# A change to a kernel

A Trainium2 kernel in Tile. Each change is traced through the code before it is run; then its result is given, and at the end why.

## The inputs

The reference program's inputs, by name, type and shape:

~~~text
x: float32 [2, 2048, 512]
ctx_1024: float32 [2, 128, 512]
mask_BxSxS2_ik1: int32 [2, 2048, 128]
L0_xattn_Wq: float32 [512, 1024]
L0_xattn_bq: float32 [1024]
L0_xattn_Wk: float32 [512, 1024]
L0_xattn_bk: float32 [1024]
L0_xattn_Wv: float32 [512, 1024]
L0_xattn_bv: float32 [1024]
L0_xattn_Wo: float32 [1024, 512]
L0_xattn_bo: float32 [512]
L0_xattn_gamma: float32 [512]
L0_xattn_beta: float32 [512]
L1_xattn_Wq: float32 [512, 512]
L1_xattn_Wk: float32 [512, 512]
L1_xattn_Wv: float32 [512, 512]
L1_xattn_Wo: float32 [512, 512]
L1_xattn_bo: float32 [512]
L1_xattn_ln_gamma: float32 [512]
L1_xattn_ln_beta: float32 [512]
~~~

## The kernel

This version passes the check below.

~~~python
import math
from contextlib import ExitStack
import concourse.bass as bass
import concourse.tile as tile
from concourse import mybir
from concourse.masks import make_identity
from concourse._compat import with_exitstack
F32 = mybir.dt.float32
AF = mybir.ActivationFunctionType
ALU = mybir.AluOpType
AX = mybir.AxisListType
PSUM = bass.MemoryType.PSUM
DRAM = bass.MemoryType.DRAM
P = 128
TB = 512
NQ = TB // P
EPS_LN = 1e-5
EPS_SM = 1e-15
LAG = 2
@with_exitstack
def two_cross_attentions(
    ctx: ExitStack,
    tc: tile.TileContext,
    x: bass.AP,
    xT: bass.AP,
    cT: bass.AP,
    maskT: bass.AP,
    wq0: bass.AP,
    bq0: bass.AP,
    wk0: bass.AP,
    bk0: bass.AP,
    wv0: bass.AP,
    bv0: bass.AP,
    wo0: bass.AP,
    bo0: bass.AP,
    g0: bass.AP,
    b0: bass.AP,
    g0c: bass.AP,
    b0c: bass.AP,
    wq1: bass.AP,
    wk1: bass.AP,
    wv1: bass.AP,
    wo1: bass.AP,
    bo1: bass.AP,
    g1: bass.AP,
    b1: bass.AP,
    out: bass.AP,
):
    nc = tc.nc
    B, S, D = x.shape
    K = maskT.shape[1]
    E = wq0.shape[1]
    H = 16
    DK = E // H
    HD = D // H
    assert K == P and DK == 64 and HD == 32
    ND = D // P
    NE = E // P
    NG = H // 4
    SPB = S // TB
    NB = B * SPB
    scaling = 1.0 / math.sqrt(HD)
    def where(t):
        return t // SPB, (t % SPB) * TB
    E_ = mybir.EngineType
    ctx.enter_context(
        tc.manual_schedule(engines={E_.PE, E_.Activation, E_.DVE, E_.Pool, E_.SP})
    )
    const = ctx.enter_context(tc.tile_pool(name="const", bufs=1))
    xs = ctx.enter_context(tc.tile_pool(name="xs", bufs=2))
    dram = ctx.enter_context(tc.tile_pool(name="dram", bufs=1, space=DRAM))
    p_sc = ctx.enter_context(tc.tile_pool(name="p_sc", bufs=1, space=PSUM))
    p_mm = ctx.enter_context(tc.tile_pool(name="p_mm", bufs=2, space=PSUM))
    p_av = ctx.enter_context(tc.tile_pool(name="p_av", bufs=2, space=PSUM))
    def sc_tiles(name, shape):
        return [p_sc.tile([P, *shape], F32, tag=f"sc{n}", name=f"{name}_{n}") for n in range(2)]
    def mm_tile(name):
        return p_mm.tile([P, TB], F32, tag="mm", name=name)
    def av_tile(name):
        return p_av.tile([P, TB], F32, tag="av", name=name)
    ident = const.tile([P, P], F32, tag="ident", name="ident")
    make_identity(nc, ident)
    mhalf = const.tile([P, 1], F32, tag="mhalf", name="mhalf")
    nc.vector.memset(mhalf, -0.5)
    ones = const.tile([P, 32], F32, tag="ones", name="ones")
    nc.vector.memset(ones, 1.0)
    idle = mm_tile("idle")
    for _ in range(6):
        nc.tensor.matmul(idle[:, :P], ident, ident, start=True, stop=True)
    one_row = const.tile([4, P], F32, tag="one_row", name="one_row")
    nc.vector.memset(one_row, 1.0)
    sel = const.tile([P, NG, K], F32, tag="sel", name="sel")
    for g in range(NG):
        for r in range(4):
            rows = slice(32 * r, 32 * (r + 1))
            nc.vector.tensor_scalar(
                sel[rows, g, :], ident[rows, 32 * r + g : 32 * r + g + 1].to_broadcast([32, K]),
                -1.0, None, ALU.mult,
            )
    rel = const.tile([P, 1], F32, tag="rel", name="rel")
    ncs = const.tile([P, NB * NE], F32, tag="ncs", name="ncs")
    k1 = const.tile([P, NG, B * K], F32, tag="k1", name="k1")
    v1 = const.tile([P, B, D], F32, tag="v1", name="v1")
    wide = const.tile([P, 2 * ND, TB], F32, tag="wide", name="wq0")
    wq0s = wide.rearrange("p c m -> p (c m)").rearrange("p (c m) -> p c m", c=ND)
    def chunks(w):
        return w.rearrange("(c p) m -> p c m", p=P)
    def columns(pool, v, name, queue=nc.sync):
        sb = pool.tile(list(v.shape), F32, tag=name, name=name)
        queue.dma_start(sb, v)
        return sb
    def row(pool, v, name):
        sb = pool.tile([P, v.shape[1]], F32, tag=name, name=name)
        nc.sync.dma_start(sb, v.partition_broadcast(P).rearrange("p o m -> p (o m)"))
        return sb
    u_dram = {
        (t, g): dram.tile([P, 2 * TB], F32, tag=f"u_{t}_{g}", name=f"u_{t}_{g}")
        for t in range(NB)
        for g in range(NG)
    }
    top_dram = {
        (t, g): dram.tile([P, 2], F32, tag=f"top_{t}_{g}", name=f"top_{t}_{g}")
        for t in range(NB)
        for g in range(NG)
    }
    rows_dram = [dram.tile([2 * NG, 4, TB], F32, tag=f"rows_{t}", name=f"rows_{t}") for t in range(NB)]
    halves = [range(0, NB // 2), range(NB // 2, NB)]
    den_dram = [
        dram.tile([len(h) * H, TB], F32, tag=f"den_{n}", name=f"den_{n}") for n, h in enumerate(halves)
    ]
    r_dram = [
        dram.tile([len(h) * H, TB], F32, tag=f"r_{n}", name=f"r_{n}") for n, h in enumerate(halves)
    ]
    def den_rows(of, t, g):
        r0 = (t % (NB // 2)) * H + 4 * g
        return of[t // (NB // 2)][r0 : r0 + 4, :]
    fours = ctx.enter_context(tc.tile_pool(name="fours", bufs=4))
    big = ctx.enter_context(tc.tile_pool(name="big", bufs=4))
    eight = ctx.enter_context(tc.tile_pool(name="eight", bufs=8))
    four = ctx.enter_context(tc.tile_pool(name="four", bufs=4))
    uTs, rs, zs, ys, open0 = {}, {}, {}, {}, {}
    def fetch_u(t, g):
        u = big.tile([P, 2, TB], F32, tag="big", name=f"uT_{t}_{g}")
        nc.sync.dma_start(u.rearrange("p j q -> p (j q)"), u_dram[t, g])
        uTs[t, g] = u
    def fetch_r(t, g):
        r = four.tile([P, TB], F32, tag="q", name=f"r_{t}_{g}")
        nc.sync.dma_start(r, den_rows(r_dram, t, g).unsqueeze(1).to_broadcast([4, 32, TB]))
        rs[t, g] = r
    def normalise(t, g):
        u, r = uTs[t, g], rs.pop((t, g))
        nc.gpsimd.tensor_tensor(u, u, r.unsqueeze(1).to_broadcast([P, 2, TB]), ALU.mult)
    def load_residual(t, i):
        b, q0 = where(t)
        z = eight.tile([P, D], F32, tag="z", name=f"z_{t}_{i}")
        nc.sync.dma_start(z, x[b, q0 + i * P : q0 + (i + 1) * P, :])
        zs[t, i] = z
    def residual(t, i):
        nc.gpsimd.tensor_tensor(zs[t, i], zs[t, i], bo0s, ALU.add)
    all_sums = {}
    def sums0(n, pool, tag, bufs):
        all_sums[n] = pool.tile([P, TB], F32, tag=tag, bufs=bufs, name=f"sums0_{n}")
        nc.sync.dma_start(all_sums[n][n * P // 2 : (n + 1) * P // 2, :], den_dram[n])
    def reciprocals0(n):
        rows = slice(n * P // 2, (n + 1) * P // 2)
        sums = all_sums[n][rows, :]
        nc.vector.tensor_scalar(sums, sums, rel[rows, :], None, ALU.add)
        nc.vector.reciprocal(sums, sums)
        nc.sync.dma_start(r_dram[n], sums)
    with tc.tile_pool(name="w1", bufs=1) as w1, tc.tile_pool(name="a2", bufs=2) as a2, tc.tile_pool(
        name="a3", bufs=3
    ) as a3, tc.tile_pool(name="a4", bufs=4) as a4:
        cTs = w1.tile([P, ND, B * K], F32, tag="cT", name="cT")
        first = w1.tile([P, 2 * ND, TB], F32, tag="first", name="wk0")
        wk0s = first.rearrange("p c m -> p (c m)").rearrange("p (c m) -> p c m", c=ND)
        W = 2 * P
        for c in (slice(0, 2), slice(2, 4)):
            nc.scalar.dma_start(cTs[:, c, :], chunks(cT)[:, c, :])
            nc.sync.dma_start(wk0s[:, c, :P], chunks(wk0)[:, c, :P])
        nc.sync.dma_start(wk0s[:, :, P : 2 * P], chunks(wk0)[:, :, P : 2 * P])
        nc.sync.dma_start(wk0s[:, :, 2 * P : 4 * P], chunks(wk0)[:, :, 2 * P : 4 * P])
        bk0s = columns(w1, bk0, "bk0", nc.scalar)
        bq0s = columns(w1, bq0, "bq0", nc.scalar)
        def load_x(t):
            b, q0 = where(t)
            xt = xs.tile([P, ND, TB], F32, tag="xt", name=f"xt_{t}")
            nc.sync.dma_start(xt, xT[b, :, q0 : q0 + TB].rearrange("(c p) q -> p c q", p=P))
            return xt
        def load_mask(t):
            b, q0 = where(t)
            m = a4.tile([P, TB], F32, tag="mask", name=f"mask_{t}")
            nc.gpsimd.dma_start(m, maskT[b, :, q0 : q0 + TB])
            return m
        masks = {0: load_mask(0)}
        xts = {0: load_x(0)}
        wv0s = []
        for n in range(E // W):
            at = slice(n * W, (n + 1) * W)
            if n == 2:
                for c in range(ND):
                    w = big.tile([P, 2, TB], F32, tag="big", name=f"wv0_{c}")
                    wv0s.append(w.rearrange("p n q -> p (n q)"))
                    nc.sync.dma_start(wv0s[c], wv0[c * P : (c + 1) * P, :])
                bv0s = row(w1, bv0, "bv0")
            if n > 1:
                nc.sync.dma_start(wk0s[:, :, at], chunks(wk0)[:, :, at])
            nc.sync.dma_start(wq0s[:, :, at], chunks(wq0)[:, :, at])
        k0 = w1.tile([P, NE, B * K], F32, tag="k0", name="k0")
        v0 = w1.tile([P, B, E], F32, tag="v0", name="v0")
        def keys0(e):
            ps = mm_tile(f"psk0_{e}")
            for c in range(ND):
                nc.tensor.matmul(
                    ps[:, : B * K], wk0s[:, c, e * P : (e + 1) * P], cTs[:, c, :],
                    start=(c == 0), stop=(c == ND - 1),
                )
            nc.scalar.activation(
                k0[:, e, :], ps[:, : B * K], AF.Identity, bias=bk0s[:, e : e + 1]
            )
        def values0(b, n):
            ps = mm_tile(f"psv0_{b}_{n}")
            at = slice(n * TB, (n + 1) * TB)
            for c in range(ND):
                nc.tensor.matmul(
                    ps, cTs[:, c, b * K : (b + 1) * K], wv0s[c][:, at],
                    start=(c == 0), stop=(c == ND - 1),
                )
            nc.vector.tensor_tensor(v0[:, b, at], ps, bv0s[:, at], ALU.add)
        def queries0(t, e):
            ps = mm_tile(f"psq0_{t}_{e}")
            for c in range(ND):
                nc.tensor.matmul(
                    ps, wq0s[:, c, e * P : (e + 1) * P], xts[t][:, c, :],
                    start=(c == 0), stop=(c == ND - 1),
                )
            q = four.tile([P, TB], F32, tag="q", name=f"q0_{t}_{e}")
            nc.scalar.activation(q, ps, AF.Identity, bias=bq0s[:, e : e + 1])
            return q
        tops0, probs0 = {}, {}
        last4 = w1.tile([P, 4], F32, tag="last4", name="last4")
        order = [(t, g) for t in range(NB) for g in range(NG)]
        def scores0(t, g, qs):
            b, _ = where(t)
            st = sc_tiles(f"st_{t}_{g}", [2, TB])
            for n, q in enumerate(qs):
                for j in range(2):
                    rows = slice(j * DK, (j + 1) * DK)
                    nc.tensor.matmul(
                        st[n][:, j, :], k0[rows, 2 * g + n, b * K : (b + 1) * K], q[rows, :],
                        start=True, stop=True,
                    )
            pair = fours.tile([P, 2, 2, TB], F32, tag="p1", name=f"sm_{t}_{g}")
            n0 = 2 * (order.index((t, g)) - len(order) + 2)
            if n0 >= 0:
                top = last4[:, n0 : n0 + 2]
            else:
                top = a2.tile([P, 2], F32, tag="top", name=f"top_{t}_{g}")
            for n in range(2):
                sm = pair[:, n]
                nc.vector.tensor_tensor_reduce(
                    out=sm, in0=st[n], in1=masks[t].unsqueeze(1).to_broadcast([P, 2, TB]),
                    scale=1.0, scalar=-3.4028234e38, op0=ALU.mult, op1=ALU.max,
                    accum_out=top[:, n : n + 1],
                )
                probs0[t, 2 * g + n] = sm
            if n0 >= 0:
                return
            nc.sync.dma_start(top_dram[t, g], top)
            every = a2.tile([P, 2 * P], F32, tag="every", name=f"every_{t}_{g}")
            flat = top_dram[t, g].rearrange("p n -> (p n)").unsqueeze(0)
            nc.sync.dma_start(every, flat.to_broadcast([P, 2 * P]))
            tops0[t, g] = every
        def exponentials0(t, g):
            i = t * NE + 2 * g
            if (t, g) in tops0:
                top = a2.tile([P, 2], F32, tag="whole", name=f"whole_{t}_{g}")
                every = tops0.pop((t, g)).rearrange("p (q n) -> p n q", n=2)
                nc.vector.tensor_reduce(top, every, AX.X, ALU.max)
                nc.vector.tensor_scalar_mul(ncs[:, i : i + 2], top, -1.0)
            for n in range(2):
                s = probs0[t, 2 * g + n]
                nc.scalar.activation(s, s, AF.Exp, bias=ncs[:, i + n : i + n + 1])
                nc.gpsimd.tensor_tensor(
                    s, s, masks[t].unsqueeze(1).to_broadcast([P, 2, TB]), ALU.mult
                )
        def attend0(t, g):
            b, _ = where(t)
            p = [probs0[t, 2 * g + j // 2][:, j % 2, :] for j in range(4)]
            ps = av_tile(f"den0_{t}_{g}")
            for j in range(4):
                nc.tensor.matmul(ps[32 * j : 32 * (j + 1), :], ones, p[j], start=True, stop=True)
            den = a4.tile([P, TB], F32, tag="den", name=f"dens0_{t}_{g}")
            nc.scalar.copy(den, ps)
            u = a3.tile([P, 2, TB], F32, tag="u", name=f"u0_{t}_{g}")
            for half in range(2):
                ps = av_tile(f"psu0_{t}_{g}_{half}")
                for j in range(4):
                    d = (4 * g + j) * DK + half * 32
                    nc.tensor.matmul(
                        ps[32 * j : 32 * (j + 1), :], v0[:, b, d : d + 32], p[j],
                        start=True, stop=True,
                    )
                nc.scalar.copy(u[:, half, :], ps)
            nc.sync.dma_start(
                den_rows(den_dram, t, g), den.rearrange("(j n) q -> j n q", n=32)[:, 0, :]
            )
            nc.sync.dma_start(u_dram[t, g], u.rearrange("p j q -> p (j q)"))
        bo0s, g0s, b0s = row(const, bo0, "bo0"), row(const, g0, "g0"), row(const, b0, "b0")
        bo1s, g1s, b1s = row(w1, bo1, "bo1"), row(const, g1, "g1"), row(const, b1, "b1")
        b0cs = columns(const, b0c, "b0c")
        g0cs = columns(const, g0c, "g0c")
        wo0s = []
        def load_wo0(n):
            w = xs.tile([P, ND, TB], F32, tag="xt", name=f"wo0_{n}")
            nc.sync.dma_start(w, chunks(wo0)[:, n * ND : (n + 1) * ND, :])
            return w
        for j, (t, g) in enumerate(order):
            if g == 0 and t + 1 < NB:
                xts[t + 1] = load_x(t + 1)
                masks[t + 1] = load_mask(t + 1)
            if t == 0 and g != 1:
                for e in range(4) if g == 0 else (2 * g, 2 * g + 1):
                    keys0(e)
            if j in (1, 9):
                for n in range(E // TB):
                    values0(j // 9, n)
            if j == 4:
                w = w1.tile([P, 2 * ND, TB], F32, tag="first", name="wkv1")
                wk1s, wv1s = w[:, :ND, :], w[:, ND:, :]
                nc.sync.dma_start(wk1s, chunks(wk1))
                nc.sync.dma_start(wv1s, chunks(wv1))
            if j == 24:
                sums0(0, w1, "sums0", 1)
            if 24 < j < 29:
                fetch_u(0, j - 25)
            if j == 29:
                wo0s.append(load_wo0(0))
            if j == 5:
                nc.gpsimd.tensor_tensor(b0s, b0s, bo1s, ALU.add)
            qs = [queries0(t, 2 * g), queries0(t, 2 * g + 1)]
            if LAG <= j < len(order) - LAG:
                attend0(*order[j - LAG])
            if 1 <= j < len(order) - 1:
                exponentials0(*order[j - 1])
            scores0(t, g, qs)
        wq1s, wo1s = wide[:, :ND, :], wide[:, ND:, :]
        wo0s.append(load_wo0(1))
        def values1(b):
            ps = mm_tile(f"psv1_{b}")
            for c in range(ND):
                nc.tensor.matmul(
                    ps, cTs[:, c, b * K : (b + 1) * K], wv1s[:, c, :],
                    start=(c == 0), stop=(c == ND - 1),
                )
            nc.scalar.copy(v1[:, b, :], ps)
        def keys1(g):
            ps = mm_tile(f"psk1_{g}")
            for c in range(ND):
                nc.tensor.matmul(
                    ps[:, : B * K], wk1s[:, c, g * P : (g + 1) * P], cTs[:, c, :],
                    start=(c == 0), stop=(c == ND - 1),
                )
            nc.scalar.copy(k1[:, g, :], ps[:, : B * K])
        two_ncs = w1.tile([P, NB * NE, 2], F32, tag="two_ncs", name="two_ncs")
        nM = w1.tile([P, 1], F32, tag="nM", name="nM")
        for i in range(NQ):
            load_residual(0, i)
        attend0(*order[-4])
        residual(0, 0)
        tr = av_tile("trtop")
        nc.tensor.transpose(tr[:4, :P], last4, ident)
        last = w1.tile([4, 1], F32, tag="last", name="last")
        nc.vector.tensor_reduce(last, tr[:4, :P], AX.X, ALU.max)
        diag = w1.tile([4, 4], F32, tag="diag", name="diag")
        nc.vector.tensor_scalar(diag, ident[:4, :4], last, -1.0, ALU.mult, ALU.mult)
        keys1(0)
        ps = av_tile("whole")
        nc.tensor.matmul(ps[:, :4], one_row, diag, start=True, stop=True)
        nc.vector.tensor_copy(ncs[:, NB * NE - 4 :], ps[:, :4])
        nc.vector.tensor_copy(two_ncs, ncs.unsqueeze(2).to_broadcast([P, NB * NE, 2]))
        nc.vector.tensor_reduce(nM, ncs, AX.X, ALU.min)
        exponentials0(*order[-2])
        keys1(1)
        trc = av_tile("trc")
        nc.tensor.transpose(trc[:, :P], two_ncs.rearrange("p i j -> p (i j)"), ident)
        nc.vector.tensor_scalar(rel, trc[:, 0:1], nM, 80.0, ALU.subtract, ALU.min)
        nc.scalar.activation(rel, rel, AF.Exp)
        nc.vector.tensor_scalar_mul(rel, rel, EPS_SM)
        attend0(*order[-3])
        exponentials0(*order[-1])
        reciprocals0(0)
        for g in range(NG):
            fetch_r(0, g)
            normalise(0, g)
        keys1(2)
        keys1(3)
        nc.sync.dma_start(wq1s, chunks(wq1))
        residual(0, 1)
        values1(0)
        attend0(*order[-2])
        values1(1)
        attend0(*order[-1])
        residual(0, 2)
        residual(0, 3)
    two = ctx.enter_context(tc.tile_pool(name="two", bufs=2))
    three = ctx.enter_context(tc.tile_pool(name="three", bufs=3))
    one = ctx.enter_context(tc.tile_pool(name="one", bufs=1))
    late = ctx.enter_context(tc.tile_pool(name="late", bufs=12))
    small = ctx.enter_context(tc.tile_pool(name="small", bufs=8))
    def statistics(z, name, scaled=True):
        bn = small.tile([P, 6], F32, tag="bn", name=f"bn{name}")
        nc.vector.bn_stats(bn, z)
        mv = small.tile([P, 2], F32, tag="mv", name=f"mv{name}")
        nc.vector.bn_aggr(mv, bn)
        rstd = small.tile([P, 1], F32, tag="rstd", name=f"rstd{name}")
        nc.vector.tensor_scalar_add(rstd, mv[:, 1:2], EPS_LN)
        nc.gpsimd.tensor_tensor(rstd, rstd, mhalf, ALU.pow)
        if not scaled:
            return rstd, mv[:, 0:1]
        shift = small.tile([P, 1], F32, tag="shift", name=f"shift{name}")
        nc.vector.tensor_scalar_mul(shift, mv[:, 0:1], -1.0)
        nc.gpsimd.tensor_tensor(shift, shift, rstd, ALU.mult)
        return rstd, shift
    def project0(t, i, half):
        if half == 0:
            open0[t, i] = (av_tile if t == 0 and i < 2 else mm_tile)(f"pso0_{t}_{i}")
        ps = open0[t, i]
        for n in range(4 * half, 4 * half + 4):
            nc.tensor.matmul(
                ps, uTs[t, n // 2][:, n % 2, i * P : (i + 1) * P], wo0s[half][:, n % 4, :],
                start=(n == 0), stop=(n == NE - 1),
            )
    def rest0(t, i):
        z = zs[t, i]
        nc.vector.tensor_tensor(z, open0.pop((t, i)), z, ALU.add)
    def moments0(t, i):
        z = zs[t, i]
        zs[t, i] = z, statistics(z, f"0_{t}_{i}")
    def norm0(t, i):
        z, (rstd, shift) = zs[t, i]
        nc.scalar.activation(z, z, AF.Identity, bias=shift, scale=rstd)
        y = late.tile([P, D], F32, tag="y", name=f"y_{t}_{i}")
        nc.gpsimd.tensor_tensor(y, z, g0s, ALU.mult)
        nc.gpsimd.tensor_tensor(y, y, b0s, ALU.add)
        zs[t, i], ys[t, i] = z, y
    yTs, q1s = {}, {}
    def turn(t, half=None):
        if half in (None, 0):
            yTs[t] = one.tile([P, ND, TB], F32, tag="yT", name=f"yT_{t}")
        rows = range(NQ) if half is None else range(2 * half, 2 * half + 2)
        at = slice(rows[0] * P, (rows[-1] + 1) * P)
        for c in range(ND):
            tr = (mm_tile if c % 2 else av_tile)(f"tr_{t}_{c}_{half}")
            for i in rows:
                z = zs[t, i]
                nc.tensor.transpose(tr[:, i * P : (i + 1) * P], z[:, c * P : (c + 1) * P], ident)
            if (half == 1 and c % 2) or (half is None and c == ND - 1):
                nc.vector.tensor_scalar(
                    yTs[t][:, c, at], tr[:, at], g0cs[:, c : c + 1], b0cs[:, c : c + 1],
                    ALU.mult, ALU.add,
                )
            else:
                nc.scalar.activation(
                    yTs[t][:, c, at], tr[:, at], AF.Identity,
                    bias=b0cs[:, c : c + 1], scale=g0cs[:, c : c + 1],
                )
    def queries1(t, g, half=None):
        if g == 0 and half in (None, 0):
            q1s[t] = two.tile([P, NG, TB], F32, tag="q1", name=f"q1_{t}")
        at = slice(0, TB) if half is None else slice(half * TB // 2, (half + 1) * TB // 2)
        ps = mm_tile(f"psq1_{t}_{g}_{half}")
        for c in range(ND):
            nc.tensor.matmul(
                ps[:, at], wq1s[:, c, g * P : (g + 1) * P], yTs[t][:, c, at],
                start=(c == 0), stop=(c == ND - 1),
            )
        nc.scalar.copy(q1s[t][:, g, at], ps[:, at])
    def maxima(t, g):
        b, _ = where(t)
        ps = sc_tiles(f"mx_{t}_{g}", [2, NQ, K])
        for i in range(NQ):
            for r in range(4):
                rows = slice(32 * r, 32 * (r + 1))
                nc.tensor.matmul(
                    ps[r // 2][:, r % 2, i, :], q1s[t][rows, g, i * P : (i + 1) * P],
                    k1[rows, g, b * K : (b + 1) * K], start=True, stop=True,
                )
        to = tops[t % 2].rearrange("p i (r n) -> p r i n", n=32)[:, :, :, g : g + 1]
        to = to.rearrange("p r i o -> p r (i o)")
        nc.vector.tensor_reduce(to[:, 2:], ps[1], AX.X, ALU.max)
        if t == NB - 1:
            nc.vector.tensor_reduce(to[:, :2], ps[0], AX.X, ALU.max)
            return
        e = fours.tile([P, 4, NQ, K], F32, tag="p1", name=f"e_{t}_{g}")
        less = three.tile([P, 2, NQ], F32, tag="less", name=f"less_{t}_{g}")
        nc.vector.tensor_scalar_mul(less, to[:, 2:, :], -scaling)
        for r in range(2, 4):
            for i in range(NQ):
                nc.scalar.activation(
                    e[:, r, i, :], ps[1][:, r - 2, i, :], AF.Exp, bias=less[:, r - 2, i : i + 1],
                    scale=scaling,
                )
        nc.vector.tensor_reduce(to[:, :2], ps[0], AX.X, ALU.max)
        nc.vector.tensor_tensor(
            e[:, :2], ps[0], to[:, :2, :].unsqueeze(3).to_broadcast([P, 2, NQ, K]), ALU.subtract
        )
        nc.scalar.activation(e[:, :2], e[:, :2], AF.Exp, scale=scaling)
        open_x[t, g] = e
    def sums1(t, g):
        to = sums[t % 2].rearrange("p i r n -> p r i n")[:, :, :, g : g + 1]
        nc.vector.tensor_reduce(
            to.rearrange("p r i o -> p r (i o)"), open_x.pop((t, g)), AX.X, ALU.add
        )
    tTs, probs1, open_x = {}, {}, {}
    def shares1(t):
        share = tops[t % 2].rearrange("p i (r n) -> p i r n", n=32)[:, :, :, NG : 2 * NG]
        nc.vector.reciprocal(share, sums[t % 2])
    def turn_maxima(t):
        tr = av_tile(f"trm_{t}")
        for i in range(NQ):
            nc.tensor.transpose(tr[:, i * P : (i + 1) * P], tops[t % 2][:, i, :], ident)
        tT = two.tile([P, TB], F32, tag="tT", name=f"tT_{t}")
        nc.vector.tensor_copy(tT, tr)
        tTs[t] = tT
        if t == NB - 1:
            return
        for r in range(4):
            nc.sync.dma_start(rows_dram[t][:, r, :], tT[32 * r : 32 * r + 2 * NG, :])
        for g in range(NG):
            p1 = fours.tile([P, 2, 2, TB], F32, tag="p1", name=f"p1_{t}_{g}").rearrange("p a b q -> p (a b) q")
            nc.sync.dma_start(p1, rows_dram[t][g].unsqueeze(0).to_broadcast([P, 4, TB]))
            probs1[t, g] = p1
        for g in range(NG):
            fetch_r1(t, g)
    def fetch_r1(t, g):
        r = three.tile([P, TB], F32, tag="r1", bufs=4, name=f"r1_{t}_{g}")
        nc.sync.dma_start(r, rows_dram[t][NG + g].unsqueeze(1).to_broadcast([4, 32, TB]))
        dens1[t, g] = r
    ctxs, dens1 = {}, {}
    def scores1(t, g):
        b, _ = where(t)
        last = t == NB - 1
        ps = sc_tiles(f"s1_{t}_{g}", [2, TB])
        for r in range(4):
            rows = slice(32 * r, 32 * (r + 1))
            nc.tensor.matmul(
                ps[r // 2][:, r % 2, :], k1[rows, g, b * K : (b + 1) * K], q1s[t][rows, g, :],
                start=True, stop=not last,
            )
        if last:
            for r in range(4):
                rows = slice(32 * r, 32 * (r + 1))
                nc.tensor.matmul(
                    ps[r // 2][:, r % 2, :], sel[rows, g, :], tTs[t][rows, :], start=False, stop=True
                )
            p1 = fours.tile([P, 2, 2, TB], F32, tag="p1", name=f"p1_{t}_{g}")
            p1 = p1.rearrange("p a b q -> p (a b) q")
        else:
            p1 = probs1[t, g]
        for n in range(2):
            at = slice(2 * n, 2 * n + 2)
            if last:
                nc.scalar.activation(p1[:, at], ps[n], AF.Exp, scale=scaling)
            else:
                nc.vector.tensor_tensor(p1[:, at], ps[n], p1[:, at], ALU.subtract)
        probs1[t, g] = p1
    def exponentials1(t, g):
        p1 = probs1[t, g]
        nc.scalar.activation(p1, p1, AF.Exp, scale=scaling)
    def attend1(t, g):
        b, _ = where(t)
        p1 = probs1.pop((t, g))
        if g == 0:
            ctxs[t] = two.tile([P, NG, TB], F32, tag="ctx", name=f"ctx_{t}")
        if t == NB - 1:
            ps = av_tile(f"den1_{t}_{g}")
            for r in range(4):
                nc.tensor.matmul(
                    ps[32 * r : 32 * (r + 1), :], ones, p1[:, r, :], start=True, stop=True
                )
            den = three.tile([P, TB], F32, tag="r1", bufs=4, name=f"dens1_{t}_{g}")
            nc.scalar.copy(den, ps)
            dens1[t, g] = den
        ps = av_tile(f"u1_{t}_{g}")
        for r in range(4):
            h = 4 * g + r
            nc.tensor.matmul(
                ps[32 * r : 32 * (r + 1), :], v1[:, b, h * HD : (h + 1) * HD], p1[:, r, :],
                start=True, stop=True,
            )
        if t == NB - 1:
            nc.scalar.copy(ctxs[t][:, g, :], ps)
            return
        nc.vector.tensor_tensor(ctxs[t][:, g, :], ps, dens1.pop((t, g)), ALU.mult)
    def divide1(t, g):
        den = dens1.pop((t, g))
        nc.vector.reciprocal(den, den)
        nc.vector.tensor_tensor(ctxs[t][:, g, :], ctxs[t][:, g, :], den, ALU.mult)
    open1 = {}
    def project1(t, i, part=None):
        if part != 1:
            open1[t, i] = (av_tile if part == 0 and i > 1 else mm_tile)(f"pso1_{t}_{i}")
        ps = open1[t, i]
        gs = range(NG) if part is None else range(2 * part, 2 * part + 2)
        for g in gs:
            nc.tensor.matmul(
                ps, ctxs[t][:, g, i * P : (i + 1) * P], wo1s[:, g, :],
                start=(g == 0), stop=(g == NG - 1),
            )
    def rest1(t, i):
        y = ys[t, i]
        nc.vector.tensor_tensor(y, open1.pop((t, i)), y, ALU.add)
    def moments1(t, i, scaled=True):
        y = ys[t, i]
        ys[t, i] = y, statistics(y, f"1_{t}_{i}", scaled)
    def whiten1(t, i):
        y, (rstd, shift) = ys[t, i]
        nc.scalar.activation(y, y, AF.Identity, bias=shift, scale=rstd)
    def gamma1(t, i):
        nc.gpsimd.tensor_tensor(ys[t, i][0], ys[t, i][0], g1s, ALU.mult)
    def beta1(t, i):
        nc.gpsimd.tensor_tensor(ys[t, i][0], ys[t, i][0], b1s, ALU.add)
    def norm1(t, i):
        whiten1(t, i)
        gamma1(t, i)
        beta1(t, i)
    def norm1_vector(t, i):
        y, (rstd, mean) = ys[t, i]
        nc.vector.scalar_tensor_tensor(
            out=y, in0=y, scalar=mean, in1=g1s, op0=ALU.subtract, op1=ALU.mult
        )
        nc.vector.scalar_tensor_tensor(out=y, in0=y, scalar=rstd, in1=b1s, op0=ALU.mult, op1=ALU.add)
    def store(t, i):
        b, q0 = where(t)
        nc.sync.dma_start(out[b, q0 + i * P : q0 + (i + 1) * P, :], ys.pop((t, i))[0])
    X, M, S, V, E, Y, O, W = maxima, turn_maxima, scores1, attend1, project1, rest1, norm1, store
    U, G, F, A, D0, J, K0, I = (
        sums1, shares1, load_residual, fetch_r, reciprocals0, rest0, moments0, moments1
    )
    C, P1, L, N, R, Pr, Z, T, Q = divide1, exponentials1, fetch_u, normalise, residual, project0, norm0, turn, queries1
    def steps(t):
        n, f, l = t + 1, t + 2, t - 1
        if n == NB:
            return [
                (X, t, 0), (V, l, 3), (E, l - 1, 2), (Y, l - 1, 2), (I, l - 1, 2), (X, t, 1), (E, l - 1, 3),
                (Y, l - 1, 3), (I, l - 1, 3), (O, l - 1, 2), (X, t, 2), (E, l, 0), (Y, l, 0), (I, l, 0),
                (O, l - 1, 3), (W, l - 1, 2), (X, t, 3), (E, l, 1), (M, t), (Y, l, 1), (I, l, 1), (O, l, 0),
                (W, l - 1, 3), (E, l, 2), (Y, l, 2), (I, l, 2), (O, l, 1), (W, l, 0), (S, t, 0), (E, l, 3),
                (Y, l, 3), (I, l, 3), (O, l, 2), (W, l, 1), (S, t, 1), (V, t, 0), (C, t, 0), (O, l, 3),
                (W, l, 2), (S, t, 2), (V, t, 1), (C, t, 1), (S, t, 3), (V, t, 2), (C, t, 2), (W, l, 3),
                (V, t, 3), (C, t, 3),
            ]
        loads = [(F, f, 0), (F, f, 1), (F, f, 2), (F, f, 3), (A, f, 0), (A, f, 1), (A, f, 2), (A, f, 3)]
        fetches = [(L, f, 0), (L, f, 1), (L, f, 2), (L, f, 3)]
        if t == -1:
            return [
                (Pr, n, 0, 0), *loads, (Pr, n, 1, 0), (Pr, n, 2, 0), (Pr, n, 3, 0), *fetches[:2],
                (Pr, n, 0, 1), (J, n, 0), (K0, n, 0), (R, f, 0), (R, f, 1), (Pr, n, 1, 1), (J, n, 1), (K0, n, 1),
                (Z, n, 0), (Pr, n, 2, 1), (J, n, 2), (K0, n, 2), (Z, n, 1), (N, f, 0), (Pr, n, 3, 1), (J, n, 3),
                (K0, n, 3), *fetches[2:], (T, n, 0), (Z, n, 2), (N, f, 1), (Q, n, 0, 0), (Z, n, 3),
                (Q, n, 1, 0), (Q, n, 2, 0), (Q, n, 3, 0), (T, n, 1), (D0, 1), (N, f, 2), (N, f, 3),
                (Q, n, 0, 1), (Q, n, 1, 1), (Q, n, 2, 1), (Q, n, 3, 1), (X, n, 0), (Pr, f, 0, 0),
                (Pr, f, 0, 1), (U, n, 0), (R, f, 2), (R, f, 3),
            ]
        if t == 0:
            return [
                (X, t, 1), (J, n, 0), (K0, n, 0), *loads, (Pr, n, 1, 0), (Z, n, 0), (Pr, n, 1, 1), (U, t, 1),
                (X, t, 2), (J, n, 1), (K0, n, 1), (Pr, n, 2, 0), (Z, n, 1), (Pr, n, 2, 1), (U, t, 2), (X, t, 3),
                (J, n, 2), (Pr, n, 3, 0), (Pr, n, 3, 1), (J, n, 3), *fetches, (U, t, 3), (G, t),
                (K0, n, 2), (K0, n, 3), (T, n, 0), (Z, n, 2), (Q, n, 0, 0), (M, t), (Z, n, 3), (Q, n, 1, 0),
                (Q, n, 2, 0), (Q, n, 3, 0), (T, n, 1), (N, f, 0), (Q, n, 0, 1), (Q, n, 1, 1), (S, t, 0),
                (P1, t, 0), (N, f, 1), (R, f, 0), (Q, n, 2, 1), (S, t, 1), (P1, t, 1), (V, t, 0), (N, f, 2),
                (Pr, f, 0, 0), (S, t, 2), (P1, t, 2), (V, t, 1), (N, f, 3), (Pr, f, 0, 1), (S, t, 3),
                (P1, t, 3), (V, t, 2), (Q, n, 3, 1), (R, f, 1), (R, f, 2),
            ]
        start = [
            (X, t, 0), (J, n, 0), (K0, n, 0), *loads, *([(V, l, 3)] if t == 1 else []), (Pr, n, 1, 0), (Z, n, 0),
            *([(R, n, 2)] if t > 1 else []), (Pr, n, 1, 1), (U, t, 0), (X, t, 1), (J, n, 1), (K0, n, 1),
            (Pr, n, 2, 0), (Z, n, 1), (R, n, 3), (Pr, n, 2, 1), (U, t, 1), (X, t, 2), (J, n, 2), (K0, n, 2),
            (Pr, n, 3, 0), (Z, n, 2), (Pr, n, 3, 1), (U, t, 2), (J, n, 3), *fetches, (X, t, 3), (K0, n, 3),
            (E, l, 0), (Y, l, 0), (U, t, 3), (G, t), (Z, n, 3), (E, l, 1), (Y, l, 1), (I, l, 0), (I, l, 1),
        ]
        if n == NB - 1:
            return start + [
                (T, n), (M, t), (O, l, 0), (Q, n, 0), (O, l, 1), (Q, n, 1), (S, t, 0), (P1, t, 0),
                (Q, n, 2), (S, t, 1), (P1, t, 1), (V, t, 0), (W, l, 0), (Q, n, 3), (S, t, 2), (P1, t, 2),
                (V, t, 1), (W, l, 1), (S, t, 3), (P1, t, 3), (V, t, 2),
            ]
        return start + [
            (N, f, 0), (E, l, 2), (O, l, 0), (M, t), (Y, l, 2), (I, l, 2), (N, f, 1), (E, l, 3), (Y, l, 3),
            (T, n), (I, l, 3), (O, l, 1), (Q, n, 0), (O, l, 2), (N, f, 2), (S, t, 0), (P1, t, 0), (Q, n, 1),
            (N, f, 3), (S, t, 1), (P1, t, 1), (V, t, 0), (O, l, 3), (R, f, 0), (W, l, 0), (Q, n, 2), (S, t, 2),
            (P1, t, 2), (V, t, 1), (W, l, 1), (Q, n, 3), (S, t, 3), (P1, t, 3), (V, t, 2), (W, l, 2),
            (Pr, f, 0, 0), (V, t, 3), (W, l, 3), (Pr, f, 0, 1), (R, f, 1),
        ]
    def go(steps):
        for step, of, *rest in steps:
            if 0 <= of < NB:
                step(of, *rest)
    tops = [one.tile([P, NQ, P], F32, tag=f"tops{n}", name=f"tops{n}") for n in range(2)]
    for n in range(2):
        nc.gpsimd.memset(tops[n], 0.0)
    sums = [one.tile([P, NQ, 4, NG], F32, tag=f"sums{n}", name=f"sums{n}") for n in range(2)]
    sums0(1, three, "r1", 4)
    for t in range(-1, NB):
        go(steps(t))
        if t == -1:
            nc.sync.dma_start(wo1s, chunks(wo1))
    t = NB - 1
    for i in range(NQ):
        project1(t, i, 0)
    for i in range(NQ):
        project1(t, i, 1)
        if i == 1:
            whiten1(t, 0)
            gamma1(t, 0)
        rest1(t, i)
        moments1(t, i, i == 0)
    beta1(t, 0)
    for i in (0, 3, 1, 2):
        if i:
            norm1_vector(t, i)
        store(t, i)
def kernel(**inputs):
    import numpy as np
    import concourse.bacc as bacc
    from concourse.bass_utils import run_bass_kernel_spmd
    a = {k: np.asarray(v) for k, v in inputs.items()}
    x, cx, mask = a["x"], a["ctx_1024"], a["mask_BxSxS2_ik1"]
    def columns(v):
        return v.reshape(-1, P).T
    wo0 = a["L0_xattn_Wo"]
    laid = {
        "x": x,
        "xT": x.transpose(0, 2, 1),
        "cT": cx.reshape(-1, cx.shape[-1]).T,
        "maskT": mask.transpose(0, 2, 1),
        "wq0": a["L0_xattn_Wq"],
        "bq0": columns(a["L0_xattn_bq"]),
        "wk0": a["L0_xattn_Wk"],
        "bk0": columns(a["L0_xattn_bk"]),
        "wv0": a["L0_xattn_Wv"],
        "bv0": a["L0_xattn_bv"][None],
        "wo0": wo0.reshape(4, 4, 2, 32, -1).transpose(0, 2, 1, 3, 4).reshape(wo0.shape),
        "bo0": a["L0_xattn_bo"][None],
        "g0": a["L0_xattn_gamma"][None],
        "b0": a["L0_xattn_beta"][None],
        "g0c": columns(a["L0_xattn_gamma"]),
        "b0c": columns(a["L0_xattn_beta"]),
        "wq1": a["L1_xattn_Wq"].T,
        "wk1": a["L1_xattn_Wk"].T,
        "wv1": a["L1_xattn_Wv"].T,
        "wo1": a["L1_xattn_Wo"].T,
        "bo1": a["L1_xattn_bo"][None],
        "g1": a["L1_xattn_ln_gamma"][None],
        "b1": a["L1_xattn_ln_beta"][None],
    }
    nc = bacc.Bacc("TRN2", target_bir_lowering=False, num_devices=1)
    arrays, args = {}, []
    for name, v in laid.items():
        v = np.ascontiguousarray(v)
        arrays[f"in_{name}_dram"] = v
        args.append(
            nc.dram_tensor(f"in_{name}_dram", v.shape, mybir.dt.from_np(v.dtype), kind="ExternalInput").ap()
        )
    res = nc.dram_tensor("out_0_dram", x.shape, F32, kind="ExternalOutput").ap()
    with tile.TileContext(nc) as tc:
        two_cross_attentions(tc, *args, res)
    r = run_bass_kernel_spmd(nc, [arrays], core_ids=[0])
    return r.results[0]["out_0_dram"]
~~~

## The check

Each version is built for the chip and then run in the instruction-level simulator with its race detector on. The run must end, and the outputs must be finite and agree with the reference within bounds. A version can fail by a data race, a semaphore race, a deadlock, NaN or inf, wrong values, a read of memory that it has not written, or a refusal by the build. The simulator fills memory that was never written with NaN and refuses most reads of bytes that still belong to an earlier tile. Tile gives a tile its slot at its first write; tiles of one tag take their slots in the order in which the code first writes them, while other ready work may be reordered; a deadlock over slots is found when the kernel is built.

## Change 1, to the kernel above

~~~diff
--- before.py
+++ after.py
@@ -16,7 +16,6 @@
 NQ = TB // P
 EPS_LN = 1e-5
 EPS_SM = 1e-15
-LAG = 2
 @with_exitstack
 def two_cross_attentions(
     ctx: ExitStack,
@@ -67,7 +66,7 @@
         tc.manual_schedule(engines={E_.PE, E_.Activation, E_.DVE, E_.Pool, E_.SP})
     )
     const = ctx.enter_context(tc.tile_pool(name="const", bufs=1))
-    xs = ctx.enter_context(tc.tile_pool(name="xs", bufs=2))
+    xs = ctx.enter_context(tc.tile_pool(name="xs", bufs=4))
     dram = ctx.enter_context(tc.tile_pool(name="dram", bufs=1, space=DRAM))
     p_sc = ctx.enter_context(tc.tile_pool(name="p_sc", bufs=1, space=PSUM))
     p_mm = ctx.enter_context(tc.tile_pool(name="p_mm", bufs=2, space=PSUM))
@@ -109,8 +108,8 @@
         sb = pool.tile(list(v.shape), F32, tag=name, name=name)
         queue.dma_start(sb, v)
         return sb
-    def row(pool, v, name):
-        sb = pool.tile([P, v.shape[1]], F32, tag=name, name=name)
+    def row(pool, v, name, tag=None):
+        sb = pool.tile([P, v.shape[1]], F32, tag=tag or name, name=name)
         nc.sync.dma_start(sb, v.partition_broadcast(P).rearrange("p o m -> p (o m)"))
         return sb
     u_dram = {
@@ -183,28 +182,35 @@
         bq0s = columns(w1, bq0, "bq0", nc.scalar)
         def load_x(t):
             b, q0 = where(t)
-            xt = xs.tile([P, ND, TB], F32, tag="xt", name=f"xt_{t}")
-            nc.sync.dma_start(xt, xT[b, :, q0 : q0 + TB].rearrange("(c p) q -> p c q", p=P))
-            return xt
+            pool, tag = (big, "big") if t // 2 % 2 else (xs, "xt")
+            tiles = []
+            for h in range(2):
+                xt = pool.tile([P, 2, TB], F32, tag=tag, name=f"xt_{t}_{h}")
+                rows = xT[b, 2 * h * P : 2 * (h + 1) * P, q0 : q0 + TB]
+                nc.sync.dma_start(xt, rows.rearrange("(c p) q -> p c q", p=P))
+                tiles.append(xt)
+            xts[t] = tiles
         def load_mask(t):
             b, q0 = where(t)
             m = a4.tile([P, TB], F32, tag="mask", name=f"mask_{t}")
             nc.gpsimd.dma_start(m, maskT[b, :, q0 : q0 + TB])
             return m
-        masks = {0: load_mask(0)}
-        xts = {0: load_x(0)}
+        xts = {}
+        masks = {0: load_mask(0), 1: load_mask(1)}
+        load_x(0)
         wv0s = []
         for n in range(E // W):
             at = slice(n * W, (n + 1) * W)
-            if n == 2:
+            if n == 1:
+                load_x(1)
                 for c in range(ND):
                     w = big.tile([P, 2, TB], F32, tag="big", name=f"wv0_{c}")
                     wv0s.append(w.rearrange("p n q -> p (n q)"))
                     nc.sync.dma_start(wv0s[c], wv0[c * P : (c + 1) * P, :])
-                bv0s = row(w1, bv0, "bv0")
+                bv0s = [row(eight, bv0[:, n * TB : (n + 1) * TB], f"bv0_{n}", "z") for n in range(E // TB)]
+            nc.sync.dma_start(wq0s[:, :, at], chunks(wq0)[:, :, at])
             if n > 1:
                 nc.sync.dma_start(wk0s[:, :, at], chunks(wk0)[:, :, at])
-            nc.sync.dma_start(wq0s[:, :, at], chunks(wq0)[:, :, at])
         k0 = w1.tile([P, NE, B * K], F32, tag="k0", name="k0")
         v0 = w1.tile([P, B, E], F32, tag="v0", name="v0")
         def keys0(e):
@@ -225,24 +231,99 @@
                     ps, cTs[:, c, b * K : (b + 1) * K], wv0s[c][:, at],
                     start=(c == 0), stop=(c == ND - 1),
                 )
-            nc.vector.tensor_tensor(v0[:, b, at], ps, bv0s[:, at], ALU.add)
+            nc.vector.tensor_tensor(v0[:, b, at], ps, bv0s[n], ALU.add)
+        s1 = w1.tile([P, NG, 2, P], F32, tag="s1", name="s1")
+        s2 = w1.tile([P, NG, 2, P], F32, tag="s2", name="s2")
+        s4 = w1.tile([P, NG, 2, P], F32, tag="s4", name="s4")
+        db0 = w1.tile([P, NE], F32, tag="db0", name="db0")
+        def halves0(g):
+            return [
+                [wq0s[:, 2 * k : 2 * k + 2, (2 * g + m) * P : (2 * g + m + 1) * P] for k in range(2)]
+                for m in range(2)
+            ]
+        def weight_sums(g):
+            (a11, a12), (a21, a22) = halves0(g)
+            nc.vector.tensor_tensor(s1[:, g], a21, a22, ALU.add)
+            nc.vector.tensor_tensor(a21, a11, a21, ALU.subtract)
+            nc.vector.tensor_tensor(s2[:, g], s1[:, g], a11, ALU.subtract)
+            nc.vector.tensor_tensor(s4[:, g], a12, s2[:, g], ALU.subtract)
+        token_sums = {}
+        def sums_tile(p, n, c):
+            return eight.tile([P, TB], F32, tag="z", name=f"t{n}_{p}_{c}")
+        def token_sums_1(p):
+            (b11, _), (b12, b22) = xts[2 * p], xts[2 * p + 1]
+            for c in range(2):
+                t1, t2 = sums_tile(p, 1, c), sums_tile(p, 2, c)
+                nc.vector.tensor_tensor(t1, b12[:, c], b11[:, c], ALU.subtract)
+                nc.vector.tensor_tensor(t2, b22[:, c], t1, ALU.subtract)
+                token_sums[p, c] = t1, t2
+        def token_sums_2(p):
+            (_, b21), (b12, b22) = xts[2 * p], xts[2 * p + 1]
+            for c in range(2):
+                t1, t2 = token_sums[p, c]
+                nc.vector.tensor_tensor(b12[:, c], b22[:, c], b12[:, c], ALU.subtract)
+                t4 = sums_tile(p, 4, c)
+                nc.vector.tensor_tensor(t4, b21[:, c], t2, ALU.subtract)
+                token_sums[p, c] = t1, t2, t4
+        queries = {}
         def queries0(t, e):
             ps = mm_tile(f"psq0_{t}_{e}")
             for c in range(ND):
                 nc.tensor.matmul(
-                    ps, wq0s[:, c, e * P : (e + 1) * P], xts[t][:, c, :],
+                    ps, wq0s[:, c, e * P : (e + 1) * P], xts[t][c // 2][:, c % 2, :],
                     start=(c == 0), stop=(c == ND - 1),
                 )
             q = four.tile([P, TB], F32, tag="q", name=f"q0_{t}_{e}")
             nc.scalar.activation(q, ps, AF.Identity, bias=bq0s[:, e : e + 1])
-            return q
+            queries[t, e] = q
+        def queries_pair(p, g, between):
+            a, b = 2 * p, 2 * p + 1
+            e0, e1 = 2 * g, 2 * g + 1
+            (a11, a12), (a21, a22) = halves0(g)
+            (b11, b21), (b12, b22) = xts[a], xts[b]
+            t1, t2, t4 = zip(*(token_sums[p, c] for c in range(2)))
+            def product(n, w, x, tile_of):
+                ps = tile_of(f"ps{n}_{p}_{g}")
+                for c in range(2):
+                    nc.tensor.matmul(
+                        ps, w[:, c, :], x[c] if isinstance(x, tuple) else x[:, c, :],
+                        start=(c == 0), stop=(c == 1),
+                    )
+                return ps
+            def q_tile(t, e):
+                queries[t, e] = four.tile([P, TB], F32, tag="q", name=f"q0_{t}_{e}")
+                return queries[t, e]
+            def add(out, ps, sb, bias=None):
+                if bias is None:
+                    nc.vector.tensor_tensor(out, ps, sb, ALU.add)
+                else:
+                    nc.vector.scalar_tensor_tensor(
+                        out=out, in0=ps, scalar=bias, in1=sb, op0=ALU.add, op1=ALU.add
+                    )
+            less1 = db0[:, e0 : e0 + 1]
+            c11 = q_tile(a, e0)
+            ps = product(1, a11, b11, mm_tile)
+            nc.scalar.activation(c11, ps, AF.Identity, bias=bq0s[:, e1 : e1 + 1])
+            c12 = q_tile(b, e0)
+            add(c12, product(6, s2[:, g], t2, mm_tile), c11)
+            c21 = q_tile(a, e1)
+            add(c21, product(7, a21, b12, av_tile), c12)
+            add(c11, product(2, a12, b21, av_tile), c11, less1)
+            between()
+            c22 = q_tile(b, e1)
+            ps = product(5, s1[:, g], t1, mm_tile)
+            add(c22, ps, c21)
+            add(c12, ps, c12, less1)
+            add(c21, product(4, a22, t4, mm_tile), c21)
+            add(c12, product(3, s4[:, g], b22, av_tile), c12)
         tops0, probs0 = {}, {}
         last4 = w1.tile([P, 4], F32, tag="last4", name="last4")
-        order = [(t, g) for t in range(NB) for g in range(NG)]
-        def scores0(t, g, qs):
+        order = [(2 * p + n, g) for p in range(NB // 2) for g in range(NG) for n in range(2)]
+        def scores0(t, g):
             b, _ = where(t)
             st = sc_tiles(f"st_{t}_{g}", [2, TB])
-            for n, q in enumerate(qs):
+            for n in range(2):
+                q = queries.pop((t, 2 * g + n))
                 for j in range(2):
                     rows = slice(j * DK, (j + 1) * DK)
                     nc.tensor.matmul(
@@ -306,45 +387,76 @@
             )
             nc.sync.dma_start(u_dram[t, g], u.rearrange("p j q -> p (j q)"))
         bo0s, g0s, b0s = row(const, bo0, "bo0"), row(const, g0, "g0"), row(const, b0, "b0")
-        bo1s, g1s, b1s = row(w1, bo1, "bo1"), row(const, g1, "g1"), row(const, b1, "b1")
+        g1s, b1s = row(const, g1, "g1"), row(const, b1, "b1")
         b0cs = columns(const, b0c, "b0c")
         g0cs = columns(const, g0c, "g0c")
         wo0s = []
-        def load_wo0(n):
-            w = xs.tile([P, ND, TB], F32, tag="xt", name=f"wo0_{n}")
-            nc.sync.dma_start(w, chunks(wo0)[:, n * ND : (n + 1) * ND, :])
-            return w
-        for j, (t, g) in enumerate(order):
-            if g == 0 and t + 1 < NB:
-                xts[t + 1] = load_x(t + 1)
-                masks[t + 1] = load_mask(t + 1)
-            if t == 0 and g != 1:
+        def load_wo0():
+            for n in range(NE // 2):
+                w = xs.tile([P, 2, TB], F32, tag="xt", name=f"wo0_{n}")
+                nc.sync.dma_start(w, chunks(wo0)[:, 2 * n : 2 * n + 2, :])
+                wo0s.append(w)
+        nc.vector.tensor_tensor(db0[:, :-1], bq0s[:, :-1], bq0s[:, 1:], ALU.subtract)
+        for i in range(len(order) // 2):
+            p, g = i // NG, i % NG
+            steps0 = order[2 * i : 2 * i + 2]
+            if g == (2 if p == 0 else 1) and p + 1 < NB // 2:
+                for t in (2 * p + 2, 2 * p + 3):
+                    load_x(t)
+                    masks[t] = load_mask(t)
+            if p == 0 and g != 1:
                 for e in range(4) if g == 0 else (2 * g, 2 * g + 1):
                     keys0(e)
-            if j in (1, 9):
+            if i == 1:
                 for n in range(E // TB):
-                    values0(j // 9, n)
-            if j == 4:
+                    values0(1, n)
+            if i == 4:
                 w = w1.tile([P, 2 * ND, TB], F32, tag="first", name="wkv1")
                 wk1s, wv1s = w[:, :ND, :], w[:, ND:, :]
                 nc.sync.dma_start(wk1s, chunks(wk1))
                 nc.sync.dma_start(wv1s, chunks(wv1))
-            if j == 24:
+                bo1s = row(four, bo1, "bo1", "q")
+                nc.gpsimd.tensor_tensor(b0s, b0s, bo1s, ALU.add)
+            if i == 12:
                 sums0(0, w1, "sums0", 1)
-            if 24 < j < 29:
-                fetch_u(0, j - 25)
-            if j == 29:
-                wo0s.append(load_wo0(0))
-            if j == 5:
-                nc.gpsimd.tensor_tensor(b0s, b0s, bo1s, ALU.add)
-            qs = [queries0(t, 2 * g), queries0(t, 2 * g + 1)]
-            if LAG <= j < len(order) - LAG:
-                attend0(*order[j - LAG])
-            if 1 <= j < len(order) - 1:
-                exponentials0(*order[j - 1])
-            scores0(t, g, qs)
+            if i == 13:
+                load_wo0()
+            def earlier(i=i):
+                exponentials0(*order[2 * i - 1])
+            if i == 0:
+                queries0(0, 0)
+                queries0(0, 1)
+            else:
+                queries_pair(p, g, earlier)
+            if i == len(order) // 2 - 1:
+                for n in range(NG):
+                    fetch_u(0, n)
+            scores0(*steps0[0])
+            if i == 0:
+                queries0(1, 0)
+                queries0(1, 1)
+                weight_sums(1)
+            else:
+                attend0(*order[2 * i - 2])
+            if i == 0:
+                token_sums_1(0)
+            elif g == NG - 1 and p + 1 < NB // 2:
+                token_sums_1(p + 1)
+            scores0(*steps0[1])
+            if i == 0:
+                for n in range(E // TB):
+                    values0(0, n)
+                token_sums_2(0)
+                weight_sums(2)
+            elif i < len(order) // 2 - 1:
+                attend0(*order[2 * i - 1])
+            if i < len(order) // 2 - 1:
+                exponentials0(*steps0[0])
+            if g == NG - 1 and p + 1 < NB // 2:
+                token_sums_2(p + 1)
+            if i in (1, 2):
+                weight_sums((3, 0)[i - 1])
         wq1s, wo1s = wide[:, :ND, :], wide[:, ND:, :]
-        wo0s.append(load_wo0(1))
         def values1(b):
             ps = mm_tile(f"psv1_{b}")
             for c in range(ND):
@@ -365,7 +477,7 @@
         nM = w1.tile([P, 1], F32, tag="nM", name="nM")
         for i in range(NQ):
             load_residual(0, i)
-        attend0(*order[-4])
+        attend0(*order[-3])
         residual(0, 0)
         tr = av_tile("trtop")
         nc.tensor.transpose(tr[:4, :P], last4, ident)
@@ -376,7 +488,10 @@
         keys1(0)
         ps = av_tile("whole")
         nc.tensor.matmul(ps[:, :4], one_row, diag, start=True, stop=True)
-        nc.vector.tensor_copy(ncs[:, NB * NE - 4 :], ps[:, :4])
+        for n in range(2):
+            t, g = order[n - 2]
+            at = t * NE + 2 * g
+            nc.vector.tensor_copy(ncs[:, at : at + 2], ps[:, 2 * n : 2 * n + 2])
         nc.vector.tensor_copy(two_ncs, ncs.unsqueeze(2).to_broadcast([P, NB * NE, 2]))
         nc.vector.tensor_reduce(nM, ncs, AX.X, ALU.min)
         exponentials0(*order[-2])
@@ -386,13 +501,12 @@
         nc.vector.tensor_scalar(rel, trc[:, 0:1], nM, 80.0, ALU.subtract, ALU.min)
         nc.scalar.activation(rel, rel, AF.Exp)
         nc.vector.tensor_scalar_mul(rel, rel, EPS_SM)
-        attend0(*order[-3])
+        keys1(2)
         exponentials0(*order[-1])
         reciprocals0(0)
         for g in range(NG):
             fetch_r(0, g)
             normalise(0, g)
-        keys1(2)
         keys1(3)
         nc.sync.dma_start(wq1s, chunks(wq1))
         residual(0, 1)
@@ -427,7 +541,7 @@
         ps = open0[t, i]
         for n in range(4 * half, 4 * half + 4):
             nc.tensor.matmul(
-                ps, uTs[t, n // 2][:, n % 2, i * P : (i + 1) * P], wo0s[half][:, n % 4, :],
+                ps, uTs[t, n // 2][:, n % 2, i * P : (i + 1) * P], wo0s[n // 2][:, n % 2, :],
                 start=(n == 0), stop=(n == NE - 1),
             )
     def rest0(t, i):
~~~

### Trace

1. Hunks in the diff's order.
 - `LAG` is removed; `xs` goes from 2 to 4 bufs.
 - `row` gains `tag`.
 - `load_x` writes two `[P, 2, TB]` tiles per block, in `xs`/"xt" or `big`/"big".
 - Prologue: two masks, `load_x(1)` and `wv0` at n == 1, `bv0` as two tiles in `eight`/"z".
 - New w1 tiles `s1`, `s2`, `s4`, `db0`; `weight_sums` rewrites part of `wq0s`; `token_sums_*` uses tag "z" and rewrites `b12`.
 - `queries_pair` makes four q tiles from seven products in mm/av banks.
 - `order` interleaves blocks 2p and 2p+1; the main loop is rebuilt; `bo1` goes to `four`/"q"; `wo0` becomes four xs tiles.
 - The tail has new `ncs` columns, `attend0` and `keys1` moves, and `wo0s[n // 2]` in `project0`.

2. Sizes. `assert K == P and DK == 64 and HD == 32` with H = 16 gives E = 1024, D = 512, ND = 4, NE = 8, NG = 4. The transpose of `two_ncs` into 128 rows fits NB = 8 and `values0` covers b = 0, 1, so B = 2. `order` has 32 entries and i runs 0..15.

3. SBUF space. xs is 2 x 8192 = 4 x 4096 bytes, unchanged. Common pools per partition: const about 38400, xs 16384, fours 32768, big 16384, eight 16384, four 8192, together 128512. First phase: cT 4096, first 16384, k0 8192, v0 8192, s1/s2/s4 12288, sums0 2048, two_ncs 512, small tiles about 256, so w1 is 51968; a2 2176, a3 12288, a4 16384. Total 211328. The unchanged second phase holds two 36864, three 8288, one 12800, late 24576, small about 1024, so 128512 + 83552 = 212064. That phase already fits, and it is larger. The SBUF limit the Trainium skill gives, about 208 KiB (212992), clears both.

4. Is the seven-product algebra right? With A_mk the weight block for output half m and contraction half k: `s1` = A21+A22, then `a21` becomes A11-A21 (S3), `s2` = s1-A11, `s4` = A12-s2. Tokens: t1 = B12-B11, t2 = B22-t1, `b12` becomes B22-B12 (T3), t4 = B21-t2, the negative of the usual T4. Then c11 = P1+bias(e1); c12 = P6+c11; c21 = P7+c12; c11 += P2+`less1`; c22 = P5+c21; c12 += P5+`less1`; c21 += P4; c12 += P3. These are C11 = P1+P2, C12 = P1+P6+P5+P3, C21 = P1+P6+P7-A22·T4, C22 = P1+P6+P7+P5. `add(c22, ps, c21)` precedes the P4 addition. Correct.

5. Biases: does every half get its own? db0[e] = bq[e]-bq[e+1], so c11 and c12 turn bq[e1] into bq[e0], and c21 and c22 keep bq[e1]. The keys agree: c12 is `(b, e0)`, c21 is `(a, e1)`. `db0[:, :-1]` leaves column 7 unwritten; the reads are `db0[:, e0 : e0 + 1]` with e0 = 0, 2, 4, 6. No unwritten read.

6. In-place rewrites: does anyone want the originals later? Pair 0, g = 0 uses plain `queries0`. `token_sums_2(0)` follows both `queries0(1, ...)`, and later products of the pair want T3. Weight groups: 1 and 2 are made at i = 0, 3 at i = 1, 0 at i = 2; first pair uses are i = 1, 2, 3 and 4. `weight_sums(0)` changes only columns that plain queries read at i = 0. For p+1, the sums run at i = 3, 7, 11, before i = 4, 8, 12. Same tiles throughout, so Tile orders these reads and writes.

7. Slots of x. xs: x0, x1 fill four slots; x4, x5 load at i = 5, after the last x0/x1 read at i = 3; wo0 loads at i = 13, after i = 11. big: wv0_0..3, last read by `values0(1, n)` at i = 1; x2, x3 load at i = 2; x6, x7 at i = 9, after i = 7; `fetch_u(0, n)` at i = 15 stands after `queries_pair(3, 3)`. Every SP load waits only for earlier code.

8. Tag "z", eight slots. bv0_0, bv0_1, four t1/t2, two t4 make exactly 8. At i = 3 `token_sums_1(1)` comes after `queries_pair(0, 3)`, so the six old tiles have had their last read and bv0 ended at i = 1. Each later pair again needs 6. Residual loads come after i = 15. Closed.

9. Tag "q", four slots. Could `bo1s` starve a pair? At i = 4 it takes a slot whose reader was `scores0` at i = 3. Its only reader is the Pool add written next, before `queries_pair(1, 0)`. That add waits on the SP load and on earlier Pool work; nothing there needs i = 4's queries. At other trips the four tiles are read by the two `scores0` calls before the next four are written.

10. Probabilities, masks, maxima. Trip i runs exp(2i-1), scores 2i, attend 2i-2, scores 2i+1, attend 2i-1, exp(2i). p1: before scores 4, entries 0 and 1 are attended; before scores 31 the live ones are 29 and 30. Four slots suffice. "every" holds at most 2i and 2i+1, with two slots. Masks 4, 5 load at i = 5, while (1, 3) gets its exp at i = 4; masks 6, 7 at i = 9 against exp of order[15] at i = 8.

11. Last trip and tail. At i = 15: exp 29, scores 30, attend 28, scores 31. The tail attends 29, then 30 and 31 after their exps. `n0` is 0 and 2 for entries 30 and 31, which are (6, 3) and (7, 3); the copies write `at = t * NE + 2 * g`, the columns `exponentials0` reads. All other ncs columns are written before `two_ncs`. `sums0(0)` at i = 12 needs blocks 0..3, whose last attend is order[15] at i = 8.

12. PSUM. sc takes 4 banks, mm 2, av 2: eight. Each product opens its own tile with `start=(c == 0)`, so `first_mm` clears only its own bank, as the Trainium skill's PSUM page requires. P1/P6/P5/P4 and P7/P2/P3 rotate over mm and av; each evacuation is written before the third tile of its tag. P5 is read twice and P4 then takes the other slot. No cycle.

13. Operands. Each added VectorE instruction has at most one PSUM input (`in0=ps`), the other in SBUF, all from partition 0, so the VectorE rules on PSUM inputs and start quadrants hold. In-place operands coincide exactly, and tensor_tensor has no 2-port mode. GpSimd's one moved add has SBUF operands. `bv0[:, n * TB : ...]` through "p o m -> p (o m)" merges a size-1 dim; the existing "p r i o -> p r (i o)" also merges one with unmatched strides, which points to acceptance of size-1 dims, though the builder's code is left out.

14. Remaining indices. `wk0s` columns to 4P come first, n = 2, 3 give the rest; keys0 makes 0..3, 4..5, 6..7 before groups 0/1, 2, 3. wo0 chunk n is tile n // 2, column n % 2, as loaded. `wide` is refilled by wq1 after the last pair.

15. Weighing. All waits point to earlier code, every new read has a prior writer, space fits, and the algebra balances. The extra fp32 additions lose few bits. The riskiest new access is the in-place T3 in `b12`, closed by `token_sums_2(0)` standing after `queries0(1, 1)`. Left over are the size-1 merge and unseen tolerances. The forecast is a pass.

Verdict before the run: it passes the check (chance of passing: 87 in 100).

### Result

The version passed the check.

## Why change 1 passed

A near version read memory that it had not written, or went out of bounds:

~~~text
RuntimeError: Attempt to read data for sbuf tensor ncs_110 (id: 12) accessed memory that's partially uninitialized
~~~

From that version to this one:

~~~diff
--- before.py
+++ after.py
@@ -489,5 +489,8 @@
         ps = av_tile("whole")
         nc.tensor.matmul(ps[:, :4], one_row, diag, start=True, stop=True)
-        nc.vector.tensor_copy(ncs[:, NB * NE - 4 :], ps[:, :4])
+        for n in range(2):
+            t, g = order[n - 2]
+            at = t * NE + 2 * g
+            nc.vector.tensor_copy(ncs[:, at : at + 2], ps[:, 2 * n : 2 * n + 2])
         nc.vector.tensor_copy(two_ncs, ncs.unsqueeze(2).to_broadcast([P, NB * NE, 2]))
         nc.vector.tensor_reduce(nM, ncs, AX.X, ALU.min)
~~~

With NB = 8 and NE = 8, `ncs` has 64 columns. Entry (t, g) owns two, starting at `t * NE + 2 * g`. The change interleaves `order` over block pairs, so its last two entries are (6, 3) and (7, 3), which own columns 54–55 and 62–63. Those two put their maxima in `last4` and skip the path on which `exponentials0` fills `ncs`. The tail must therefore write exactly those four columns. `at = t * NE + 2 * g`, with `order[n - 2]`, does so.

The near version kept `nc.vector.tensor_copy(ncs[:, NB * NE - 4 :], ps[:, :4])`, which fills columns 60–63. Columns 54 and 55 then had no writer. Columns 60–61, already filled for (7, 2), got the values of (6, 3).

Its message names `ncs_110` as partially uninitialized. The reader is likely the copy into `two_ncs`, the next line that reads all of `ncs`.

In the passing kernel before the change the same slice was right, because the old `order` ended in (7, 2) and (7, 3), which own 60–61 and 62–63. The rule comes from the code's column formula, and the read check from the message.

The trace in hindsight. The forecast was right. Step 11 decided it: it placed entries 30 and 31 at (6, 3) and (7, 3) and matched `at = t * NE + 2 * g` to what `exponentials0` reads. Step 15 named the in-place `b12` rewrite as riskiest, while the near run shows that the `ncs` columns were an easy place to slip; step 11 had closed them.

Step 13 rested on a guess about merging a size-1 dim, and step 15 left the tolerances open. The pass settles both for the builder and the simulator; a run on a chip is not run.

To carry over. When a change reorders an iteration list, recompute every slice that hard-codes where the list's last entries land, here the final columns of `ncs`, against the index formula that the readers use.
